# A change to a kernel

A Trainium2 kernel in Tile. Each change is traced through the code before it is run; then its result is given, and at the end why.

## The inputs

From the reference program:

~~~python
kernel_name = 'mk_cond_seq_d4_seqx_r4_36b2bd'
~~~

The reference program's inputs, by name, type and shape:

~~~text
x: float32 [64, 64, 256]
cond_256: float32 [64, 64]
L0_cond_norm_w: float32 [256, 64]
L0_cond_up_w: float32 [2048, 256]
L0_cond_down_w: float32 [256, 1024]
L1_cond_attn_gamma_w: float32 [256, 64]
L1_cond_attn_beta_w: float32 [256, 64]
L1_cond_W_q: float32 [256, 256]
L1_cond_W_k: float32 [256, 256]
L1_cond_W_v: float32 [256, 256]
L1_cond_W_o: float32 [256, 256]
L1_cond_attn_alpha_w: float32 [256, 64]
L1_cond_ffn_gamma_w: float32 [256, 64]
L1_cond_ffn_beta_w: float32 [256, 64]
L1_cond_gate_w: float32 [1024, 256]
L1_cond_hidden_w: float32 [1024, 256]
L1_cond_out_w: float32 [256, 1024]
L1_cond_out_b: float32 [256]
L1_cond_ffn_alpha_w: float32 [256, 64]
L2_cond_weight: float32 [256]
L2_cond_bias: float32 [256]
L2_cond_lin_w: float32 [256, 64]
L2_cond_lin_b: float32 [256]
L3_cond_Wd: float32 [128, 256]
L3_cond_bd: float32 [128]
L3_cond_Wu: float32 [256, 128]
L3_cond_bu: float32 [256]
L3_cond_Wdd: float32 [32768, 64]
L3_cond_bdd: float32 [32768]
L3_cond_Wdu: float32 [32768, 64]
L3_cond_bdu: float32 [32768]
~~~

## The kernel

This version passes the check below. Parts that the changes do not touch are left out, as marked.

~~~python
from contextlib import ExitStack
import concourse.bass as bass
import concourse.tile as tile
from concourse import mybir
from concourse.masks import make_identity
from concourse._compat import with_exitstack
F32 = mybir.dt.float32
F32R = mybir.dt.float32r
BF16 = mybir.dt.bfloat16
AF = mybir.ActivationFunctionType
ALU = mybir.AluOpType
AX = mybir.AxisListType
PSUM = bass.MemoryType.PSUM
DRAM = bass.MemoryType.DRAM
P = 128
NB = 64
L = 64
D = 256
NTOK = NB * L
T = 512
NBLK = NTOK // T
BB = T // L
TT = T // P
FF = 1024
BN = 128
X1 = 5
MAGIC = 12582912.0
V_NORM, V_AG, V_AB, V_AA, V_FG, V_FB, V_FA, V_LIN = range(8)
@with_exitstack
def tile_kernel(ctx: ExitStack, tc, xT, x, condT, cw, upT, downT, qkvT, woT, ghT, outT_w,
                vecs, rows, g1, g2, gb, out):
    nc = tc.nc
    const = ctx.enter_context(tc.tile_pool(name="const", bufs=1))
    wts = ctx.enter_context(tc.tile_pool(name="wts", bufs=1))
    main = ctx.enter_context(tc.tile_pool(name="main", bufs=1))
    dram = ctx.enter_context(tc.tile_pool(name="dram", bufs=1, space=DRAM))
    x1d = dram.tile([NTOK, D], F32, name="x1d")
    x2d = dram.tile([NTOK, D], F32, name="x2d")
    alphad = dram.tile([3, NB, D], F32, name="alphad")
    s1d = dram.tile([2, NB, 128, BN], F32, name="s1d")
    s2d = dram.tile([2, NB, 64, D], F32, name="s2d")
    pools = {}
    side = ExitStack()
    pools["kv"] = side.enter_context(tc.tile_pool(name="kv", bufs=1, side="right"))
    phase = ExitStack()
    pools["a"] = phase.enter_context(tc.tile_pool(name="a", bufs=1))
    pools["ps"] = phase.enter_context(tc.tile_pool(name="psa", bufs=1, space=PSUM))
    pools["tags"] = dict(mm=8)
    uid = [0]
    def bank(tag):
        uid[0] += 1
        tags = pools["tags"]
        if tag not in tags:
            tag = "mm"
        return pools["ps"].tile([P, 512], F32, tag=tag, bufs=tags[tag], name=f"{tag}_{uid[0]}")
    def banks(tag, n):
        uid[0] += 1
        return pools["ps"].tile([P, n, 512], F32, tag=tag, bufs=pools["tags"][tag], name=f"{tag}_{uid[0]}")
    def block(name):
        return main.tile([P, TT, D], F32, tag="x1", bufs=X1, name=name)
    def tok(ap, i):
        return ap[i * T:(i + 1) * T, :].rearrange("(t p) d -> p t d", p=P)
    def mm3(out, l, r, first, last):
        nc.tensor.matmul(out, lhsT=l[0], rhs=r[0], start=first, stop=False)
        nc.tensor.matmul(out, lhsT=l[0], rhs=r[1], start=False, stop=False)
        nc.tensor.matmul(out, lhsT=l[1], rhs=r[0], start=False, stop=last)
    def b3(ap):
        return ap.rearrange("p (b l) -> p b l", l=L)
    E = mybir.EngineType
# ... lines 70 to 72 left out
    ident = const.tile([P, P], F32, name="ident")
    make_identity(nc, ident)
    nhalf = const.tile([P, TT], F32, name="nhalf")
    nc.gpsimd.memset(nhalf, -0.5)
    ct = const.tile([P, NB], F32, name="ct")
    cwn = main.tile([64, D], F32, tag="st", bufs=2, name="cwn")
    nc.sync.dma_start(out=ct[0:64], in_=condT)
    nc.scalar.dma_start(out=cwn, in_=cw[:, V_NORM, :])
    gl = pools["a"].tile([P, NB], F32, name="gl")
    cv = const.tile([P, 8, 2, NB], F32, name="cv")
    vc = const.tile([P, 7, 2], F32, name="vc")
    w2 = const.tile([P, 2], F32, name="w2")
    par = const.tile([P, 2], F32, name="par")
    def bc(v, c, i, bs=slice(0, BB)):
        n = bs.stop - bs.start
        return cv[:, v, c, i * BB + bs.start:i * BB + bs.stop].unsqueeze(2).broadcast_to([P, n, L])
    def cond_vector(cwv, pb, o=0):
        for c in range(2):
            nc.tensor.matmul(pb[:, o + c * NB:o + (c + 1) * NB], lhsT=cwv[:, c * P:(c + 1) * P], rhs=ct[0:64],
                             start=True, stop=True)
        return pb[:, o:o + 2 * NB].rearrange("p (c b) -> p c b", c=2)
    def cond_norm():
        nc.vector.tensor_scalar(cv[:, V_NORM], cond_vector(cwn, bank("mm")), 1.0, None, ALU.add)
    crest = {}
    def cond_load():
        nc.sync.dma_start(out=vc, in_=vecs)
        bo = crest["bo"] = pools["a"].tile([NB, D], F32, name="bo")
        nc.sync.dma_start(out=bo, in_=rows[0:1, :].broadcast_to([NB, D]))
        cwt = crest["w"] = pools["kv"].tile([P, TT, 2, 8, 32], F32, tag="vb", bufs=2, name="cwt")[:, :2].rearrange("p a e h d -> p (a e) (h d)")
        nc.gpsimd.tensor_copy(cwt[:, 0, 0:1], gl[:, 0:1])
        nc.sync.dma_start(out=cwt[0:64], in_=cw[:, 1:5, :])
        nc.sync.dma_start(out=cwt[64:128, 0:3], in_=cw[:, 5:8, :])
    def cond_rest():
        part = const.tile([P, 1], mybir.dt.int32, name="part")
        nc.gpsimd.iota(part, pattern=[[0, 1]], base=0, channel_multiplier=1)
        pbit = const.tile([P, 1], mybir.dt.int32, name="pbit")
        nc.vector.tensor_scalar(pbit, part, 16, None, ALU.bitwise_and)
        pf = const.tile([P, 1], F32, name="pf")
        nc.vector.tensor_copy(pf, pbit)
        nc.vector.tensor_scalar(par[:, 1:2], pf, 1.0 / 16.0, None, ALU.mult)
        nc.vector.tensor_scalar(par[:, 0:1], pf, -1.0 / 16.0, 1.0, ALU.mult, ALU.add)
        nc.vector.tensor_tensor(w2, vc[:, 1, :], vc[:, 1, :], ALU.mult)
        bo = crest["bo"]
        al = main.tile([NB, 3, D], F32, tag="xn", bufs=1, name="al")
        pbs = [bank("mm") for _ in range(4)]
        cwt = crest["w"]
        for k in range(4):
            for c in range(2):
                for h in range(2 if k < 3 else 1):
                    hs = slice(64 * h, 64 * h + 64)
                    nc.tensor.matmul(pbs[h][:, (2 * k + c) * NB:(2 * k + c + 1) * NB],
                                     lhsT=cwt[hs, k, c * P:(c + 1) * P], rhs=ct[hs], start=True, stop=True)
        for h, k in ((0, V_AA - 1), (1, V_FA - 5)):
            hs = slice(64 * h, 64 * h + 64)
            nc.tensor.matmul(pbs[2 + h][:NB, :D], lhsT=ct[hs], rhs=cwt[hs, k], start=True, stop=True)
        src = [pb.rearrange("p (v c b) -> p v c b", c=2, b=NB) for pb in pbs[:2]]
        nc.vector.tensor_copy(cv[:, 1:5], src[0])
        nc.vector.tensor_copy(cv[:, 5:7], src[1][:, 0:2])
        for h in range(2):
            nc.vector.tensor_copy(al[:, h], pbs[2 + h][:NB, :D])
        th = main.tile([P, 2, NB], F32, tag="st", bufs=2, name="th")
        for c in range(2):
            nc.scalar.activation(th[:, c], src[1][:, 2, c], AF.Tanh, bias=vc[:, 3, c:c + 1])
        nc.vector.tensor_tensor(al[:, 2], al[:, 1], bo, ALU.mult)
        nc.gpsimd.dma_start(out=alphad.rearrange("v b d -> b v d"), in_=al)
        for c in range(2):
            nc.vector.tensor_scalar(th[:, c], th[:, c], vc[:, 2, c:c + 1], vc[:, 1, c:c + 1], ALU.add, ALU.mult)
            nc.vector.tensor_scalar(cv[:, V_LIN, c], th[:, c], vc[:, 2, c:c + 1], None, ALU.add)
    class Splitter:
        def __init__(self, eng, *jobs):
            self.eng = eng
            self.todo = [(hi, lo, src.rearrange("(c p) n -> p c n", p=P), c, slice(j, j + step))
                         for hi, lo, src, kc, n, step in jobs for c in range(kc) for j in range(0, n, step)]
            self.there = []
        def load(self):
            if self.todo:
                hi, lo, v, c, js = self.todo.pop(0)
                uid[0] += 1
                st = main.tile([P, 512], F32, tag="st", bufs=2, name=f"st{uid[0]}")[:, :js.stop - js.start]
                nc.sync.dma_start(out=st, in_=v[:, c, js])
                self.there.append((hi[:, c, js], lo[:, c, js], st))
        def turn(self):
            if self.there:
                hi, lo, st = self.there.pop(0)
                nc.scalar.copy(hi, st)
                self.eng.tensor_tensor(lo, st, hi.bitcast(F32), ALU.subtract)
            self.load()
    def two(pool, name, kc, n):
        return [pool.tile([P, kc, n], F32R, name=f"{name}{k}") for k in range(2)]
    qkv = two(wts, "qkv", 2, 3 * D)
    wo = two(wts, "wo", 2, D)
    def rsqrt(ss, scale, eps, name, n=TT):
        ms = main.tile([P, TT], F32, tag="ms", bufs=2, name=f"ms_{name}")
        nc.gpsimd.tensor_scalar(ms[:, :n], ss, scale, eps, ALU.mult, ALU.add)
        rs = main.tile([P, TT], F32, tag="rs", bufs=2, name=f"rs_{name}")
        nc.gpsimd.tensor_tensor(rs[:, :n], ms[:, :n], nhalf[:, :n], ALU.pow)
        return rs
    def rms(xb, name):
        ss = main.tile([P, TT], F32, tag="ss", bufs=2, name=f"ss{name}")
        for t in range(TT):
            junk = main.tile([P, D], F32, tag="junk", bufs=1, name=f"junk{name}_{t}")
            nc.scalar.activation(junk, xb[:, t], AF.Square, accum_out=ss[:, t:t + 1])
        return rsqrt(ss, 1.0 / D, 1e-6, name)
    def parts(name):
        return [main.tile([P, 2, T], F32R, tag=k, bufs=2, name=f"{k}{name}") for k in ("xh", "xl")]
    def split(hl, c, xs, eng=None):
        nc.scalar.copy(hl[0][:, c], xs)
        (eng or nc.vector).tensor_tensor(hl[1][:, c], xs, hl[0][:, c].bitcast(F32), ALU.subtract)
    def norm_tm(xb, rs, name, scalar=False):
        xn = main.tile([P, TT, D], F32, tag="xn", bufs=1, name=f"xn{name}")
        for t in range(TT):
            if scalar:
                nc.scalar.activation(xn[:, t], xb[:, t], AF.Copy, scale=rs[:, t:t + 1])
            else:
                nc.vector.tensor_scalar(xn[:, t], xb[:, t], rs[:, t:t + 1], None, ALU.mult)
        return xn, parts(name)
    def norm_turn(xn, hl, i, c, vg, vb):
        pt = bank("mm")
        for t in range(TT):
            nc.tensor.transpose(pt[:, t * P:(t + 1) * P], xn[:, t, c * P:(c + 1) * P], ident)
        uid[0] += 1
        xg = main.tile([P, T], F32, tag="xg", bufs=2, name=f"xg{uid[0]}")
        nc.vector.tensor_tensor(b3(xg), b3(pt), bc(vg, c, i), ALU.mult)
        nc.gpsimd.tensor_tensor(b3(xg), b3(xg), bc(vb, c, i), ALU.add)
        return lambda: split(hl, c, xg, nc.gpsimd)
    def norm_fm(*args):
        norm_turn(*args)()
    def load_rows(which, tag, i):
        at = pools["bc"].tile([P, TT, D], F32, tag=tag, bufs=1, name=f"rows{which}_{i}")
        for h in range(2):
            src = alphad[which, i * BB:(i + 1) * BB, :].rearrange("(t h) d -> h t d", h=2)[h:h + 1]
            nc.sync.dma_start(out=at[h * 64:(h + 1) * 64], in_=src.broadcast_to([64, TT, D]))
        return at
    GC = 512
    gen_left = [(g, sd, k) for g, sd in ((g1, s1d), (g2, s2d)) for k in range(16384 // (2 * GC))]
    gen_loaded, gen_made, gen_staged, gen_halves, gen_count = [], [], [], [], [0]
    def gen_load(after=None):
        if gen_left:
            g, sd, k = gen_left.pop(0)
            ks = slice(k * 2 * GC, (k + 1) * 2 * GC)
            uid[0] += 1
            gt = pools["a"].tile([P, 2 * GC], F32, tag="gt", bufs=4, name=f"gt{uid[0]}")
            if after is not None:
                nc.gpsimd.tensor_copy(gt[:, 0:1], after)
            nc.sync.dma_start(out=gt, in_=g[:, ks])
            gen_loaded.append((gt, sd.rearrange("s b x y -> b s (x y)")[:, :, ks]))
    def gen_make():
        if gen_loaded:
            gt, dst = gen_loaded.pop(0)
            pb = [bank("gen") for _ in range(2)]
            for s, c in ((0, 0), (1, 1), (0, 1), (1, 0)):
                h = slice(s * 64, (s + 1) * 64)
                nc.tensor.matmul(pb[s][c * 64:(c + 1) * 64], lhsT=gl[h], rhs=gt[h, c * GC:(c + 1) * GC],
                                 start=True, stop=True, tile_position=(64 * s, 64 * c))
            gen_made.append((pb, dst))
    def gen_stage():
        if gen_made:
            pb, dst = gen_made.pop(0)
            uid[0] += 1
            k = gen_count[0]
            gen_count[0] += 1
            if k == 0:
                gen_halves.append(pools["kv"].tile([P, 2, 2, GC], F32, tag="kb", bufs=2, name="stgs"))
            stg = pools["kv"].tile([P, 2, GC], F32, tag="qf", bufs=2, name=f"stg{k}") if k % 2 else gen_halves[0][:, k // 2 % 2]
            for s in range(2):
                nc.scalar.copy(stg[:, s], pb[s])
            gen_staged.append((stg, dst))
    def gen_store():
        if gen_staged:
            stg, dst = gen_staged.pop(0)
            for c in range(2):
                nc.gpsimd.dma_start(out=dst[:, :, c * GC:(c + 1) * GC], in_=stg[c * 64:(c + 1) * 64])
    def l0(hooks):
        pool = pools["a"]
        up = two(pool, "up", 2, 2 * FF)
        wq = pool.tile([P, 8, D], BF16, name="wq")
        sa = const.tile([P, 2], F32, name="sa")
        sb = const.tile([P, 4], F32, name="sb")
        wm = sb[:, 1:2]
        blk, til = {}, {}
        ups, xfs = {}, {}
        def load_up(j, queue, chunks=slice(0, 2)):
            if j not in ups:
                ups[j] = main.tile([P, 2, 512], F32, tag="x1", bufs=X1, name=f"upst{j}")
            queue.dma_start(out=ups[j][:, chunks],
                            in_=upT.rearrange("(c p) n -> p c n", p=P)[:, chunks, j * 512:(j + 1) * 512])
        def half_hi(j, c):
            nc.scalar.copy(up[0][:, c, j * 512:(j + 1) * 512], ups[j][:, c])
        def half_lo(j, c):
            js = slice(j * 512, (j + 1) * 512)
            nc.vector.tensor_tensor(up[1][:, c, js], ups[j][:, c], up[0][:, c, js].bitcast(F32), ALU.subtract)
        def ternary_load():
            wd = pools["kv"].tile([P, 8, D], F32, tag="kb", bufs=2, name="wd")
            til["wd"] = [wd[:, 4 * j:4 * j + 4] for j in range(2)]
            for j in range(2):
                nc.gpsimd.tensor_copy(wd[:, 4 * j, 0:1], ups[3][:, j, 0:1])
            for j in range(2):
                nc.sync.dma_start(out=til["wd"][j], in_=downT.rearrange("(f p) d -> p f d", p=P)[:, 4 * j:4 * j + 4, :])
        def ternary():
            for j in range(2):
                wj = main.tile([P, 4, D], F32, tag="xn", bufs=1, name=f"wj{j}")
                nc.scalar.activation(wj, til["wd"][j], AF.Abs, accum_out=sa[:, j:j + 1])
        def ternary_rest():
            wd, ones = til.pop("wd"), til.pop("ones")
            pb = bank("mm")
            nc.tensor.matmul(pb[:, 0:2], lhsT=ones, rhs=sa, start=True, stop=True)
            nc.vector.tensor_reduce(sb[:, 0:1], pb[:, 0:2], AX.X, ALU.add)
            nc.vector.tensor_scalar(sb[:, 1:2], sb[:, 0:1], 1.0 / (FF * D), 1e-5, ALU.mult, ALU.max)
            nc.vector.reciprocal(sb[:, 2:3], sb[:, 1:2])
            for j in range(2):
                wj = main.tile([P, 4, D], F32, tag="xn", bufs=1, name=f"wk{j}")
                nc.vector.tensor_scalar(wj, wd[j], sb[:, 2:3], MAGIC, ALU.mult, ALU.add)
                nc.vector.tensor_scalar(wj, wj, -MAGIC, 1.0, ALU.add, ALU.min)
                nc.vector.tensor_scalar(wq[:, 4 * j:4 * j + 4, :], wj, -1.0, None, ALU.max)
        def prep_load(i):
            xf = pool.tile([P, 2, T], F32, tag="xf", bufs=1, name=f"xf{i}")
            xt = None if i == 0 else block(f"xt{i}")
            xfs[i] = xf
            blk[i] = [xt, None, parts(f"l0_{i}"), None]
            src = xT.rearrange("(c p) t -> p c t", p=P)[:, :, i * T:(i + 1) * T]
            if i == 0:
                nc.sync.dma_start(out=xf[:, :, :T // 2], in_=src[:, :, :T // 2])
            else:
                nc.sync.dma_start(out=xf, in_=src)
                nc.sync.dma_start(out=xt, in_=tok(x, i))
        def rest_load():
            xf = xfs[0]
            ups[3] = main.tile([P, 2, 512], F32, tag="x1", bufs=X1, name="upst3")
            ups[1] = main.tile([P, 2, 512], F32, tag="x1", bufs=X1, name="upst1")
            xt = blk[0][0] = block("xt0")
            nc.gpsimd.tensor_copy(ups[3][0:64, 0, 0:1], cwn[:, 0:1])
            load_up(3, nc.sync)
            load_up(1, nc.sync)
            nc.sync.dma_start(out=xt, in_=tok(x, 0))
            nc.sync.dma_start(out=xf[:, :, T // 2:], in_=xT.rearrange("(c p) t -> p c t", p=P)[:, :, T // 2:T])
            nc.sync.dma_start(out=ct[64:128], in_=condT)
        def prep_parts(i, bs=slice(0, BB)):
            xf, hl = xfs[i], blk[i][2]
            ts = slice(bs.start * L, bs.stop * L)
            xss = []
            for c in range(2):
                xs = main.tile([P, T], F32, tag="xg", bufs=2, name=f"xs{i}_{c}_{bs.start}")[:, ts]
                nc.vector.tensor_tensor(b3(xs), b3(xf[:, c, ts]), bc(V_NORM, c, i, bs), ALU.mult)
                xss.append(xs)
            for c in range(2):
                yield
                nc.scalar.copy(hl[0][:, c, ts], xss[c])
                nc.vector.tensor_tensor(hl[1][:, c, ts], xss[c], hl[0][:, c, ts].bitcast(F32), ALU.subtract)
        def prep_scale(i):
            blk[i][1] = rms(blk[i][0], f"l0_{i}")
        def first(tiles):
            for n in tiles:
                til[n] = pool.tile([P, FF], F32, tag="h", bufs=2, name=f"h{n}")
                til[n, 0] = bank("up"), bank("up")
            for k, off in enumerate((FF, 0)):
                o = slice(off, off + 512)
                for c in range(2):
                    for x, w in ((0, 0), (0, 1), (1, 0)):
                        for n in tiles:
                            ts = slice(n % TT * P, (n % TT + 1) * P)
                            nc.tensor.matmul(til[n, 0][k], lhsT=blk[n // TT][2][x][:, c, ts], rhs=up[w][:, c, o],
                                             start=c + x + w == 0, stop=c + x == 2)
        def upper(n, ch, part=None):
            i, t = divmod(n, TT)
            xt, rs, (xh, xl), _ = blk[i]
            ts = slice(t * P, (t + 1) * P)
            if ch == 0 and part is None:
                til[n] = pool.tile([P, FF], F32, tag="h", bufs=2, name=f"h{n}")
            h = til[n]
            if part is None:
                til[n, ch] = pg, pv = bank("up"), bank("up")
                for dst, off in ((pg, FF), (pv, 0)):
                    o = slice(off + ch * 512, off + (ch + 1) * 512)
                    for c in range(2):
                        mm3(dst, (xh[:, c, ts], xl[:, c, ts]), (up[0][:, c, o], up[1][:, c, o]), c == 0, c == 1)
            pg, pv = til.pop((n, ch))
            g = pool.tile([P, 512], F32, tag="g", bufs=2, name=f"g{n}_{ch}")
            nc.scalar.activation(g, pg, AF.Gelu, scale=rs[:, t:t + 1])
            nc.vector.scalar_tensor_tensor(h[:, ch * 512:(ch + 1) * 512], pv, rs[:, t:t + 1], g,
                                           ALU.mult, ALU.mult)
        def quant(n):
            h = til[n]
            am = pool.tile([P, 4], F32, tag="am", bufs=6, name=f"am{n}")
            nc.vector.tensor_reduce(am[:, 0:1], h, AX.X, ALU.max, apply_absolute_value=True)
            nc.vector.tensor_scalar(am[:, 1:2], am[:, 0:1], 1e-5, 1.0 / 127.0, ALU.max, ALU.mult)
            nc.vector.reciprocal(am[:, 2:3], am[:, 1:2])
            nc.vector.tensor_scalar(h, h, am[:, 2:3], MAGIC, ALU.mult, ALU.add)
            q = pool.tile([P, FF], BF16, tag="q", bufs=3, name=f"q{n}")
            nc.vector.tensor_scalar(q, h, -MAGIC, 127.0, ALU.add, ALU.min)
            qt = pool.tile([P, 8, P], BF16, tag="qt", bufs=5, name=f"qt{n}")
            nc.sync.dma_start_transpose(out=qt, in_=q)
            til[n] = (am, qt)
        def lower(n):
            i, t = divmod(n, TT)
            am, qt = til.pop(n)
            if t == 0 and i > 0:
                blk[i][3] = block(f"x1_{i}")
            xt, x1 = blk[i][0], blk[i][3]
            nc.vector.tensor_scalar(am[:, 3:4], am[:, 1:2], wm, None, ALU.mult)
            py = bank("mm")
            for f in range(8):
                nc.tensor.matmul(py[:, :D], lhsT=qt[:, f, :], rhs=wq[:, f, :], start=f == 0, stop=f == 7)
            nc.vector.scalar_tensor_tensor(x1[:, t], py[:, :D], am[:, 3:4], xt[:, t], ALU.mult, ALU.add)
            if t == TT - 1:
                nc.gpsimd.dma_start(out=tok(x1d, i), in_=x1)
                del blk[i]
        def warm(n):
            pb = bank("mm")
            for _ in range(n):
                nc.tensor.transpose(pb[:, :P], ident, ident)
        for c in range(2):
            load_up(2, nc.scalar, slice(c, c + 1))
        prep_load(0)
        til["ones"] = pool.tile([P, P], F32, name="ones")
        nc.scalar.activation(sa, nhalf[:, 0:2], AF.Gelu)
        nc.gpsimd.memset(til["ones"], 1.0)
        for c in range(2):
            load_up(0, nc.scalar, slice(c, c + 1))
        rest_load()
        warm(12)
        half_hi(2, 0)
        cond_norm()
        warm(10)
        for c, _ in enumerate(prep_parts(0, slice(0, BB // 2))):
            if c == 1:
                half_hi(2, 1)
            half_lo(2, c)
        for c in range(2):
            half_hi(0, c)
            half_lo(0, c)
        first((0, 1))
        for j in (3, 1):
            for c in range(2):
                half_hi(j, c)
                half_lo(j, c)
        prep_scale(0)
        for _ in prep_parts(0, slice(BB // 2, BB)):
            pass
        upper(0, 0, "rest")
        upper(1, 0, "rest")
        nc.vector.tensor_scalar(gl, ct, 0.1, None, ALU.mult)
        ordered.close()
        ordered.enter_context(tc.manual_schedule(engines=engines))
        N = NBLK * TT
        visits = (5, 8, 11, 15, 18, 22, 25, 29)
        for n in range(N + 2):
            if n < N:
                if n > 1:
                    upper(n, 0)
                if n == 0:
                    ternary_load()
                if n in visits:
                    for _ in range(4):
                        gen_make()
                        gen_stage()
                for _ in range(0 if n == 4 else 2 if n in visits and (n + 3 in visits or n == visits[-1]) else 1):
                    gen_load(blk[0][0][:, n, 0:1] if n < 4 else None)
                    gen_store()
                upper(n, 1)
                if n == 1:
                    ternary()
                    blk[0][3] = block("x1_0")
                if n == 2:
                    ternary_rest()
                if n % TT == 0 and n // TT + 1 < NBLK:
                    prep_load(n // TT + 1)
                if n % TT == 1 and n // TT + 1 < NBLK:
                    for _ in prep_parts(n // TT + 1):
                        pass
                if n % TT == 2 and n // TT + 1 < NBLK:
                    prep_scale(n // TT + 1)
            if n == N - 1:
                quant(n)
            for hook in hooks.get(n, ()):
                hook()
            if n < N - 1:
                quant(n)
            if n > 3:
                for k in range({4: 0, N + 1: N - 1}.get(n, n - 3), {N: N - 1, N + 1: N}.get(n, n - 2)):
                    lower(k)
    ablk, units = {}, {}
    def a_start(i):
        a_load(i)
        a_begin(i)
        a_scale(i)
    def a_load(i):
        x1 = block(f"ax1_{i}")
        nc.sync.dma_start(out=x1, in_=tok(x1d, i))
        ablk[i] = dict(x1=x1)
    def a_begin(i):
        ablk[i]["rs"] = rms(ablk[i]["x1"], f"a{i}")
    def a_scale(i):
        ablk[i]["n"] = norm_tm(ablk[i]["x1"], ablk[i]["rs"], f"a{i}")
    def a_norm(i, c):
        norm_fm(*ablk[i]["n"], i, c, V_AG, V_AB)
    def a_val(i, tp):
        kv, vx = pools["kv"], pools["vx"]
        xh, xl = ablk[i]["n"][1]
        pv = bank("mm")
        for u in range(2):
            ts = slice((2 * tp + u) * P, (2 * tp + u + 1) * P)
            for c in range(2):
                mm3(pv[:, u * D:(u + 1) * D], (xh[:, c, ts], xl[:, c, ts]),
                    (qkv[0][:, c, 2 * D:], qkv[1][:, c, 2 * D:]), c == 0, c == 1)
        for e in range(2):
            nc.scalar.copy(vx[:, 2 * tp:2 * tp + 2, e, :, e * 16:(e + 1) * 16],
                           pv.rearrange("p (u e h d) -> p u e h d", u=2, e=2, d=16)[:, :, e])
        if tp == 0:
            return
        vb = kv.tile([P, TT, 2, 8, 32], F32, tag="vb", bufs=2, name=f"vb{i}")
        for e in range(2):
            for h in range(2):
                nc.sync.dma_start(out=vb[e * 64:(e + 1) * 64, :, h], in_=vx[h * 64:(h + 1) * 64, :, e])
        ablk[i]["vb"] = vb
        ablk[i]["qf"] = kv.tile([P, 2, T], F32, tag="qf", bufs=2, name=f"qf{i}")
        ablk[i]["kb"] = kv.tile([P, 2, BB, 2, L], F32, tag="kb", bufs=2, name=f"kb{i}")
    def a_qk(i, m, which):
        xh, xl = ablk[i]["n"][1]
        dst = bank("mm")
        o = slice(which * D + m * P, which * D + (m + 1) * P)
        for c in range(2):
            mm3(dst, (qkv[0][:, c, o], qkv[1][:, c, o]), (xh[:, c], xl[:, c]), c == 0, c == 1)
        if which == 0:
            nc.scalar.copy(ablk[i]["qf"][:, m], dst)
        else:
            for e in range(2):
                nc.scalar.activation(ablk[i]["kb"][:, m, :, e, :], b3(dst), AF.Copy, scale=par[:, e:e + 1])
    def a_ahead(i, k):
        [lambda: a_norm(i, 0), lambda: a_norm(i, 1), lambda: a_val(i, 0), lambda: a_val(i, 1),
         lambda: a_qk(i, 0, 1), lambda: a_qk(i, 0, 0), lambda: a_qk(i, 1, 1), lambda: a_qk(i, 1, 0)][k]()
    def a_score(w):
# ... lines 504 to 507 left out
        for u in range(2):
            for m in range(2):
                for j in range(4):
                    js = slice(32 * j, 32 * (j + 1))
                    for h in range(2):
                        b = 4 * tp + 2 * u + h
# ... lines 514 to 517 left out
        units[w] = dict(pS=pS, ex=[], pts=[], mx=pool.tile([P, 2, 32], F32, tag="mx", bufs=2, name=f"mx{w}"))
    def a_shift(w, e):
        pool, U = pools["b"], units[w]
        sv = U["pS"][:, 2 * e:2 * e + 2].rearrange("p j (a l) -> p (j a) l", l=L)
        ms = U["mx"][:, 0, 16 * e:16 * e + 16]
        nc.vector.tensor_reduce(ms, sv, AX.X, ALU.max)
        ex = pool.tile([P, 16, L], F32, tag="ex2", bufs=2, name=f"ex{w}_{e}")
        nc.vector.tensor_tensor(ex, sv, ms.unsqueeze(2).broadcast_to([P, 16, L]), ALU.subtract)
        U["ex"].append(ex)
    def a_exp(w, e):
        ex = units[w]["ex"][e]
        nc.scalar.activation(ex, ex, AF.Exp, scale=0.25)
    def a_sum(w, e):
        pool, U = pools["b"], units[w]
        nc.vector.tensor_reduce(U["mx"][:, 1, 16 * e:16 * e + 16], U["ex"][e], AX.X, ALU.add)
    def a_recip(w):
        pool, U = pools["b"], units[w]
        rz = U["rz"] = pool.tile([P, 4, 4, 2], F32, tag="rz", bufs=2, name=f"rz{w}")
        nc.vector.reciprocal(rz, U["mx"][:, 1].rearrange("p (j a h) -> p a j h", j=4, h=2))
    def a_rows(w):
        rp = units[w]["rp"] = pools["b"].tile([P, 32, 16], F32, tag="rp", bufs=1, name=f"rp{w}")
        nc.scalar.copy(rp, units[w]["rz"].rearrange("p a j h -> p (a j h)").unsqueeze(2).broadcast_to([P, 32, 16]))
    def a_turn(w, e):
        U = units[w]
        pv = U["ex"][e].rearrange("p (b h) l -> p b (h l)", h=2)
        pt = pools["b"].tile([P, 2, 512], F32, tag="pts", bufs=2, name=f"pts{w}_{e}")
        for k in range(2):
# ... lines 545 to 547 left out
            if w % 2 == 1 and k == 1:
                nc.vector.tensor_copy(pt[:, k], pT)
            else:
                nc.scalar.copy(pt[:, k], pT)
        U["pts"].append(pt)
    def a_weigh(w):
        i, tp = w // 2, w % 2
        pool = pools["b"]
        U = units.pop(w)
# ... lines 557 to 566 left out
        of = pool.tile([P, 512], F32, tag="of", bufs=1, name=f"of{w}")
        nc.scalar.copy(of, po)
        pr = bank("mm")
        for a in range(4):
            nc.tensor.transpose(pr[:, a * P:(a + 1) * P], rp[:, 8 * a:8 * a + 8].rearrange("p h d -> p (h d)"), ident)
        nc.vector.tensor_tensor(of, of, pr, ALU.mult)
        units[w, "f"] = of
    def a_parts(w):
        pool = pools["b"]
        of = units.pop((w, "f"))
        oh = pool.tile([P, 512], F32R, tag="oh", bufs=3, name=f"oh{w}")
        ol = pool.tile([P, 512], F32R, tag="ol", bufs=3, name=f"ol{w}")
        nc.scalar.copy(oh, of)
        (nc.vector if w == 2 * NBLK - 1 else nc.gpsimd).tensor_tensor(ol, of, oh.bitcast(F32), ALU.subtract)
        units[w, "o"] = (oh, ol)
    def a_project(w):
# ... lines 583 to 586 left out
        x1, at, x2 = ablk[i]["x1"], ablk[i]["at"], ablk[i]["x2"]
        py = bank("mm")
# ... lines 589 to 592 left out
        dst = x2[:, 2 * tp:2 * tp + 2]
        nc.vector.tensor_tensor(dst, py.rearrange("p (t d) -> p t d", d=D), at[:, 2 * tp:2 * tp + 2], ALU.mult)
        nc.gpsimd.tensor_tensor(dst, dst, x1[:, 2 * tp:2 * tp + 2], ALU.add)
        if tp == 1:
            nc.gpsimd.dma_start(out=tok(x2d, i), in_=x2)
            del ablk[i]
    fblk, fun = {}, {}
    KEPT = (8 * NBLK - 4, 8 * NBLK - 3)
    def f_start(i):
        f_load(i)
        f_begin(i)
        f_scale(i)
    def f_load(i):
        x2 = block(f"fx2_{i}")
        nc.sync.dma_start(out=x2, in_=tok(x2d, i))
        fblk[i] = dict(x2=x2)
    def f_begin(i):
        fblk[i]["rs"] = rms(fblk[i]["x2"], f"f{i}")
    def f_scale(i):
        fblk[i]["n"] = norm_tm(fblk[i]["x2"], fblk[i]["rs"], f"f{i}", i > 0)
    def f_norm(i, c):
        norm_fm(*fblk[i]["n"], i, c, V_FG, V_FB)
    def f_rows(i):
        fblk[i]["at"] = load_rows(1, "alpha", i)
        fblk[i]["ab"] = load_rows(2, "ab", i)
    def f_base(i):
        x2, ab = fblk[i]["x2"], fblk[i]["ab"]
        for tp in range(TT // 2):
            s = slice(2 * tp, 2 * tp + 2)
            nc.gpsimd.tensor_tensor(x2[:, s], x2[:, s], ab[:, s], ALU.add)
    def f_products(n):
        i, f = divmod(n, 8)
        gh = pools["gh"]
        xh, xl = fblk[i]["n"][1]
        pg, pv = bank("gh"), bank("gh")
        for dst, off in ((pg, 0), (pv, FF)):
            o = slice(off + f * P, off + (f + 1) * P)
            for c in range(2):
                mm3(dst, (gh[0][:, c, o], gh[1][:, c, o]), (xh[:, c], xl[:, c]), c == 0, c == 1)
        return pg, pv
    def f_inner(n):
        pg, pv = f_products(n)
        sg = main.tile([P, T], F32, tag="st", bufs=2, name=f"sg{n}")
        nc.scalar.activation(sg, pg, AF.Silu)
        nc.vector.tensor_tensor(sg, pv, sg, ALU.mult)
        return sg
    def f_keep(n):
        pg, pv = f_products(n)
        nc.scalar.copy(room[n][:, 0], pg)
        nc.vector.tensor_copy(room[n][:, 1], pv)
    def f_silu(n):
        nc.scalar.activation(room[n][:, 0], room[n][:, 0], AF.Silu)
    def f_kept(n):
        g, v = room[n][:, 0], room[n][:, 1]
        nc.vector.tensor_tensor(g, v, g, ALU.mult)
        return g
    def f_parts(n, sg):
        pool = pools["b"]
        if n in KEPT:
            if n == KEPT[0]:
                fun["kept"] = parts("kept")
            h_hi, h_lo = (k[:, n - KEPT[0]] for k in fun["kept"])
        else:
            h_hi = pool.tile([P, T], F32R, tag="oh", bufs=3, name=f"hhi{n}")
            h_lo = pool.tile([P, T], F32R, tag="ol", bufs=3, name=f"hlo{n}")
        nc.scalar.copy(h_hi, sg)
        nc.vector.tensor_tensor(h_lo, sg, h_hi.bitcast(F32), ALU.subtract)
        fun[n] = (h_hi, h_lo)
    def f_outer(n, tiles=range(TT)):
        i, f = divmod(n, 8)
        h_hi, h_lo = fun[n]
        wout = pools["wout"]
        if f == 0:
            fblk[i]["acc"] = [bank("acc") for _ in range(2)]
        acc = fblk[i]["acc"]
        for t in tiles:
            ts = slice(t * P, (t + 1) * P)
            mm3(acc[t // 2][:, (t % 2) * D:(t % 2 + 1) * D], (h_hi[:, ts], h_lo[:, ts]),
                (wout[0][:, f], wout[1][:, f]), f == 0 and t % 2 == 0, f == 7 and t % 2 == 1)
    def f_scaled(i, k):
        B = fblk[i]
        if k == 0:
            B["x3"] = block(f"x3_{i}")
            B["st"] = pools["c"].tile([P, TT, 6], F32, tag="bst", bufs=2, name=f"bst{i}")
            B["mv"] = pools["c"].tile([P, TT, 2], F32, tag="bmv", bufs=2, name=f"bmv{i}")
        s = slice(2 * k, 2 * k + 2)
        nc.vector.tensor_tensor(B["x3"][:, s], B["acc"][k].rearrange("p (t d) -> p t d", d=D), B["at"][:, s], ALU.mult)
    def f_added(i, k):
        B = fblk[i]
        s = slice(2 * k, 2 * k + 2)
        nc.vector.tensor_tensor(B["x3"][:, s], B["x3"][:, s], B["x2"][:, s], ALU.add)
    def f_stats(i, k):
        B = fblk[i]
        for t in (2 * k, 2 * k + 1):
            nc.vector.bn_stats(B["st"][:, t], B["x3"][:, t])
            nc.vector.bn_aggr(B["mv"][:, t], B["st"][:, t])
    def f_center(i, tiles, rs):
        B, n, t0 = fblk[i], len(tiles), tiles[0]
        nm = pools["c"].tile([P, TT], F32, tag="nm", bufs=2, name=f"nm{i}_{t0}")
        nc.vector.scalar_tensor_tensor(nm[:, :n], B["mv"][:, t0:t0 + n, 0], -1.0, rs[:, :n], ALU.mult, ALU.mult)
        for k, t in enumerate(tiles):
            nc.scalar.activation(B["x3"][:, t], B["x3"][:, t], AF.Identity, bias=nm[:, k:k + 1], scale=rs[:, k:k + 1])
    def f_weights(i, which):
        pool = pools["c"]
        B = fblk[i]
        B[which] = []
        for k in range(2):
            bs = slice(i * BB + 4 * k, i * BB + 4 * k + 4)
            if which == "wd":
                w = pool.tile([P, 4, 2, BN], F32, tag="wd", bufs=4, name=f"wd{i}_{k}")
                for c in range(2):
                    nc.sync.dma_start(out=w[:, :, c, :], in_=s1d[c, bs].rearrange("b d n -> d b n"))
            else:
                w = pool.tile([P, 4, D], F32, tag="wu", bufs=4, name=f"wu{i}_{k}")
                for s in range(2):
                    nc.sync.dma_start(out=w[s * 64:(s + 1) * 64], in_=s2d[s, bs].rearrange("b n d -> n b d"))
            B[which].append(w)
    def f_common(i, which, k):
        w = fblk[i][which][k]
        if which == "wd":
            w = w.rearrange("p b c n -> p b (c n)")
        row = pools["bias"][:, int(which == "wu")]
        for h in range(2):
            nc.gpsimd.tensor_tensor(w[:, 2 * h:2 * h + 2], w[:, 2 * h:2 * h + 2],
                                    row.unsqueeze(1).broadcast_to([P, 2, D]), ALU.add)
    def f_adapt(i, c):
        B = fblk[i]
        if c == 0:
            B["x4"] = pools["c"].tile([P, 2, T], F32, tag="x4", bufs=2, name=f"x4_{i}")
        pt = bank("mm")
        for t in range(TT):
            nc.tensor.transpose(pt[:, t * P:(t + 1) * P], B["x3"][:, t, c * P:(c + 1) * P], ident)
        nc.vector.scalar_tensor_tensor(b3(B["x4"][:, c]), b3(pt), w2[:, c:c + 1], bc(V_LIN, c, i),
                                       ALU.mult, ALU.add)
    def f_turn(i, k):
        B = fblk[i]
        if k == 0:
            B["x4"] = pools["c"].tile([P, 2, T], F32, tag="x4", bufs=2, name=f"x4_{i}")
# ... lines 731 to 735 left out
        H = T // 2
        for c in range(2):
            nc.vector.scalar_tensor_tensor(
                b3(B["x4"][:, c, k * H:(k + 1) * H]), b3(pt[:, c * H:(c + 1) * H]), w2[:, c:c + 1],
                cv[:, V_LIN, c, i * BB + 4 * k:i * BB + 4 * k + 4].unsqueeze(2).broadcast_to([P, 4, L]),
                ALU.mult, ALU.add)
    def f_down(i, half=None):
        B = fblk[i]
        if half in (None, 0):
            B["dn"] = pools["c"].tile([P, T], F32, tag="dn", bufs=1, name=f"dn{i}")
        b0, b1 = (0, BB) if half is None else (half * BB // 2, (half + 1) * BB // 2)
        pd = bank("mm" if half is None else "acc")
        for b in range(b0, b1):
            for c in range(2):
                for s in range(2):
                    nc.tensor.matmul(pd[s * 64:(s + 1) * 64, (b - b0) * L:(b - b0 + 1) * L],
                                     lhsT=B["wd"][b // 4][:, b % 4, c, s * 64:(s + 1) * 64],
                                     rhs=B["x4"][:, c, b * L:(b + 1) * L], start=c == 0, stop=c == 1,
                                     tile_position=(0, 64 * s))
        nc.scalar.activation(B["dn"][:, b0 * L:b1 * L], pd[:, :(b1 - b0) * L], AF.Relu, bias=vc[:, 5, 0:1])
    def f_up_products(i, half=None, between=lambda pus: None):
        B = fblk[i]
        b0, b1 = (0, BB) if half is None else (half * BB // 2, (half + 1) * BB // 2)
        pus = []
        for c in range(2):
            pu = bank("mm" if half is None else "gh")
            pus.append(pu)
            for b in range(b0, b1):
# ... lines 764 to 772 left out
    def f_up_store(i, pus, half=None, chunks=range(2)):
        B = fblk[i]
        if half in (None, 0) and chunks[0] == 0:
            B["yo"] = pools["c"].tile([P, 2, T], F32, tag="yo", bufs=1, name=f"yo{i}") if i + 1 < NBLK else \
                main.tile([P, 2, T], F32, tag="xn", bufs=1, name=f"yo{i}")
        yo, n = B["yo"], T if half is None else T // 2
        o = 0 if half is None else half * n
        for c in chunks:
            nc.vector.scalar_tensor_tensor(yo[:, c, o:o + n], pus[c][:, :n], vc[:, 4, c:c + 1], B["x4"][:, c, o:o + n],
                                           ALU.add, ALU.add)
            nc.sync.dma_start(out=out[c * P:(c + 1) * P, i * T + o:i * T + o + n], in_=yo[:, c, o:o + n])
    def f_last(i):
        B = fblk[i]
        def outer(k, steps):
            for f in steps:
                f_outer(8 * i + f, range(2 * k, 2 * k + 2))
        def root(k):
            return rsqrt(B["mv"][:, 2 * k:2 * k + 2, 1], 1.0, 1e-5, f"ln{i}_{k}", 2)
# ... lines 791 to 813 left out
    vx = pools["vx"] = pools["kv"].tile([P, TT, 2, 8, 32], F32, name="vx")
    nc.gpsimd.memset(vx, 0.0)
    splits = Splitter(nc.vector, (qkv[0], qkv[1], qkvT, 2, 3 * D, 256), (wo[0], wo[1], woT, 2, D, 256))
    hooks = {2: [cond_load], 6: [cond_rest], 7: [splits.load]}
# ... lines 818 to 821 left out
    def turn_ahead(c):
        turned.append(norm_turn(*ablk[1]["n"], 1, c, V_AG, V_AB))
# ... lines 824 to 834 left out
    fw = ctx.enter_context(tc.tile_pool(name="fw", bufs=1, reuse_waits="tile"))
    pools["b"] = pools["bc"] = ctx.enter_context(tc.tile_pool(name="b", bufs=1, reuse_waits="tile"))
    phase = ExitStack()
    pools["ps"] = phase.enter_context(tc.tile_pool(name="psb", bufs=1, space=PSUM, reuse_waits="tile"))
    pools["tags"] = dict(S=1, mm=4)
    pools["gh"] = two(fw, "gh", 2, 2 * FF)
    pools["wout"] = two(fw, "wout", 8, D)
    splits = Splitter(nc.gpsimd, (*pools["gh"], ghT, 2, 2 * FF, 512), (*pools["wout"], outT_w, 8, D, 256))
    splits.load()
    N = NBLK * 8
    W = 2 * NBLK
    def rooms():
        kv = pools["kv"]
        k0 = kv.tile([P, 2, 2, T], F32, tag="kb", bufs=2, name="keep0")
        k1 = kv.tile([P, 2, T], F32, tag="qf", bufs=2, name="keep1")
        return [k0[:, 0], k0[:, 1], k1]
    def a_norm_turn(i, c):
        if i < NBLK:
            return norm_turn(*ablk[i]["n"], i, c, V_AG, V_AB)
        return norm_turn(*fblk[0]["n"], 0, c, V_FG, V_FB)
    late = []
    for w in range(W):
        i, tp = divmod(w, 2)
        todo = [lambda k=k: a_ahead(i + 1, k) for k in ((2, 3, 4) if tp == 0 else (5, 6, 7))]
        if i + 1 == NBLK:
            if tp == 0:
                room = rooms()
            todo = [lambda: f_keep(0), lambda: f_keep(1)] if tp == 0 else [lambda: f_keep(2), lambda: a_turn(w, 0)]
            todo.append((lambda: None) if tp == 0 else (lambda: f_silu(0)))
        a_score(w)
        a_shift(w, 0)
# ... lines 866 to 910 left out
    pools["ps"] = ctx.enter_context(tc.tile_pool(name="psc", bufs=1, space=PSUM, reuse_waits="tile"))
# ... lines 912 to 936 left out
    pools["c"] = ctx.enter_context(tc.tile_pool(name="c", bufs=1, side="right", reuse_waits="tile"))
    bias = pools["bias"] = pools["c"].tile([P, 2, D], F32, name="bias")
    gbt = pools["c"].tile([P, 4, D], F32, tag="yo", bufs=1, name="gbt")
    nc.sync.dma_start(out=gbt, in_=gb)
    late = []
    for n in range(5, N):
# ... lines 943 to 954 left out
        if more and f in (5, 6):
            late = [norm_turn(*fblk[i + 1]["n"], i + 1, f - 5, V_FG, V_FB)]
        up = i - 2 if more and f == 7 else i - 2 if not more and f == 0 else -1
        if up >= 0:
            def between(pus):
                f_up_store(up, pus, chunks=range(1))
                if more:
                    f_down(i - 1)
# ... lines 963 to 967 left out
        if n > 5:
            f_outer(n - 2, range(2 if n - 2 in KEPT else TT))
        if n == 6:
            for k in range(2):
                nc.vector.scalar_tensor_tensor(bias[:, k], gbt[:, 2 * k + 1], 0.1, gbt[:, 2 * k], ALU.mult, ALU.add)
        if i > 0:
            if f == 1:
# ... lines 975 to 987 left out
        if f == 2 and i > 0:
            f_rows(i)
        if f == (6 if more else 1):
            f_weights(i, "wd")
        if f == (7 if more else 1):
            f_weights(i, "wu")
        if more and f == 7:
            f_common(i, "wd", 0)
            f_base(i)
        if i > 0 and f == 0:
            f_common(i - 1, "wd", 1)
        if i > 0 and f in (3, 4):
            f_common(i - 1, "wu", f - 3)
# ... lines 1001 to 1008 left out
def kernel(x, cond_256, L0_cond_norm_w, L0_cond_up_w, L0_cond_down_w, L1_cond_attn_gamma_w,
# ... lines 1010 to 1017 left out
    def col(v):
        v = np.asarray(v)
        if v.shape[0] == P:
            return np.stack([v, v], axis=1)
        return v.reshape(2, P).T
# ... lines 1023 to 1030 left out
    def gmat(w, n0, n1):
        wt = np.asarray(w).reshape(n0, n1, 64).transpose(2, 1, 0).reshape(64, 2, n0 * n1 // 2)
        return wt.transpose(1, 0, 2).reshape(P, n0 * n1 // 2)
# ... lines 1034 to 1047 left out
    args = {k: nc.dram_tensor(f"in_{k}", v.shape, mybir.dt.from_np(v.dtype), kind="ExternalInput").ap()
            for k, v in arrays.items()}
    args["out"] = nc.dram_tensor("out_y", (D, NTOK), F32, kind="ExternalOutput").ap()
# ... lines 1051 to 1056 left out
~~~

## The check

Each version is built for the chip and then run in the instruction-level simulator with its race detector on. The run must end, and the outputs must be finite and agree with the reference within bounds. A version can fail by a data race, a semaphore race, a deadlock, NaN or inf, wrong values, a read of memory that it has not written, or a refusal by the build. The simulator fills memory that was never written with NaN and refuses most reads of bytes that still belong to an earlier tile. Tile gives a tile its slot at its first write; tiles of one tag take their slots in the order in which the code first writes them, while other ready work may be reordered; a deadlock over slots is found when the kernel is built.

## Change 1, to the kernel above

~~~diff
--- before.py
+++ after.py
@@ -265,7 +265,7 @@
             wd = pools["kv"].tile([P, 8, D], F32, tag="kb", bufs=2, name="wd")
             til["wd"] = [wd[:, 4 * j:4 * j + 4] for j in range(2)]
             for j in range(2):
-                nc.gpsimd.tensor_copy(wd[:, 4 * j, 0:1], ups[3][:, j, 0:1])
+                nc.gpsimd.tensor_copy(wd[:, 4 * j, 0:1], ups[1][:, j, 0:1])
             for j in range(2):
                 nc.sync.dma_start(out=til["wd"][j], in_=downT.rearrange("(f p) d -> p f d", p=P)[:, 4 * j:4 * j + 4, :])
         def ternary():
@@ -291,7 +291,8 @@
             blk[i] = [xt, None, parts(f"l0_{i}"), None]
             src = xT.rearrange("(c p) t -> p c t", p=P)[:, :, i * T:(i + 1) * T]
             if i == 0:
-                nc.sync.dma_start(out=xf[:, :, :T // 2], in_=src[:, :, :T // 2])
+                for c in range(2):
+                    nc.sync.dma_start(out=xf[:, c, :T // 2], in_=src[:, c, :T // 2])
             else:
                 nc.sync.dma_start(out=xf, in_=src)
                 nc.sync.dma_start(out=xt, in_=tok(x, i))
@@ -300,10 +301,10 @@
             ups[3] = main.tile([P, 2, 512], F32, tag="x1", bufs=X1, name="upst3")
             ups[1] = main.tile([P, 2, 512], F32, tag="x1", bufs=X1, name="upst1")
             xt = blk[0][0] = block("xt0")
-            nc.gpsimd.tensor_copy(ups[3][0:64, 0, 0:1], cwn[:, 0:1])
+            nc.gpsimd.tensor_copy(ups[3][:, 0, 0:1], xf[:, 0, 0:1])
             load_up(3, nc.sync)
+            nc.sync.dma_start(out=xt, in_=tok(x, 0))
             load_up(1, nc.sync)
-            nc.sync.dma_start(out=xt, in_=tok(x, 0))
             nc.sync.dma_start(out=xf[:, :, T // 2:], in_=xT.rearrange("(c p) t -> p c t", p=P)[:, :, T // 2:T])
             nc.sync.dma_start(out=ct[64:128], in_=condT)
         def prep_parts(i, bs=slice(0, BB)):
@@ -380,12 +381,12 @@
             pb = bank("mm")
             for _ in range(n):
                 nc.tensor.transpose(pb[:, :P], ident, ident)
-        for c in range(2):
-            load_up(2, nc.scalar, slice(c, c + 1))
+        load_up(2, nc.scalar, slice(0, 1))
         prep_load(0)
         til["ones"] = pool.tile([P, P], F32, name="ones")
         nc.scalar.activation(sa, nhalf[:, 0:2], AF.Gelu)
         nc.gpsimd.memset(til["ones"], 1.0)
+        load_up(2, nc.scalar, slice(1, 2))
         for c in range(2):
             load_up(0, nc.scalar, slice(c, c + 1))
         rest_load()
@@ -393,19 +394,25 @@
         half_hi(2, 0)
         cond_norm()
         warm(10)
-        for c, _ in enumerate(prep_parts(0, slice(0, BB // 2))):
-            if c == 1:
+        for c in range(2):
+            xs = main.tile([P, T], F32, tag="xg", bufs=2, name=f"xs0_{c}_0")[:, :T // 2]
+            (xh, xl), ts = blk[0][2], slice(0, T // 2)
+            nc.vector.tensor_tensor(b3(xs), b3(xfs[0][:, c, ts]), bc(V_NORM, c, 0, slice(0, BB // 2)), ALU.mult)
+            nc.scalar.copy(xh[:, c, ts], xs)
+            half_lo(2, c)
+            nc.vector.tensor_tensor(xl[:, c, ts], xs, xh[:, c, ts].bitcast(F32), ALU.subtract)
+            if c == 0:
                 half_hi(2, 1)
-            half_lo(2, c)
         for c in range(2):
             half_hi(0, c)
             half_lo(0, c)
         first((0, 1))
         for j in (3, 1):
+            if j == 1:
+                prep_scale(0)
             for c in range(2):
                 half_hi(j, c)
                 half_lo(j, c)
-        prep_scale(0)
         for _ in prep_parts(0, slice(BB // 2, BB)):
             pass
         upper(0, 0, "rest")
@@ -426,7 +433,7 @@
                         gen_make()
                         gen_stage()
                 for _ in range(0 if n == 4 else 2 if n in visits and (n + 3 in visits or n == visits[-1]) else 1):
-                    gen_load(blk[0][0][:, n, 0:1] if n < 4 else None)
+                    gen_load(xfs[0][:, n % 2, T // 2:T // 2 + 1] if n < 4 else None)
                     gen_store()
                 upper(n, 1)
                 if n == 1:
~~~

### Trace

1. The hunks, in the diff's order.
- `ternary_load`: the copies that seed `wd` read `ups[1]` instead of `ups[3]`.
- `prep_load(0)`: the first half of `xf` is loaded by two DMAs, one per chunk `c`.
- `rest_load`: the copy that seeds `ups[3]` reads `xf[:, 0, 0:1]` on 128 partitions instead of `cwn` on 64. The load of `xt` moves ahead of `load_up(1)`.
- Start of `l0`: chunk 1 of `ups[2]` is loaded after `prep_load(0)`, the Gelu and the memset.
- The `prep_parts(0, first half)` loop is written out, with new tiles of tag `xg`.
- `prep_scale(0)` moves between the `half` passes of `j = 3` and `j = 1`.
- Main loop: `gen_load` for `n < 4` receives `xfs[0][:, n % 2, T // 2:T // 2 + 1]` instead of a column of `blk[0][0]`. This touches tag `xf` (`bufs=1`) and tag `gt` (`bufs=4`).

2. `ternary_load`. Who writes `ups[1][:, j, 0:1]`? `load_up(1, nc.sync)` in `rest_load` loads both chunks, long before `n = 0`. Does the slot survive? Tag `x1` has `X1 = 5` slots, and the first five writes are `ups[2]`, `ups[0]`, `ups[3]`, `xt0`, `ups[1]`. The sixth tile, `xt1`, is written by `prep_load(1)` at `n = 0`, after `ternary_load` in code. `ups[2]` is finished by `half_lo(2, 1)`, so a slot is available to `xt1`. This closes.

3. `prep_load(0)`. `xf[:, c, :256]` from `src[:, c, :256]` is [128, 256] on both sides, and the two chunks are disjoint and cover the old region. It closes by shapes.

4. `rest_load`. Is `xf[:, 0, 0:1]` written before the Pool copy reads it? The `c = 0` DMA of `prep_load(0)` writes column 0 on all 128 partitions, and `rest_load` follows it in code. The destination `ups[3][:, 0, 0:1]` is one column, which `load_up(3)` then overwrites, ordered as a write after a write. Source and destination are fp32 in SBUF, legal for GpSimd. `xt` and `ups[1]` only swap first writes, within the five slots. `cwn` loses one reader and is still read by `cond_norm`.

5. Start of `l0`. Is chunk 1 of `ups[2]` in place for `half_hi(2, 1)`? The second call finds `2 in ups`, reuses the tile and loads `chunks = slice(1, 2)`. It precedes `half_hi(2, 1)` in code, so the dependency is tracked.

6. The written-out loop. For `c = 0`: `xs` is a [128, 256] view, `b3` makes it [128, 4, 64], and `bc(V_NORM, 0, 0, slice(0, 4))` is [128, 4, 64]. `xh` takes the copy. `half_lo(2, 0)` needs `half_hi(2, 0)`, issued before `cond_norm()`. Then `xl` is formed and `half_hi(2, 1)` runs. For `c = 1`, `half_lo(2, 1)` finds that high half written. All four regions that `first` reads from the first half of `blk[0][2]` exist. `upper` unpacks its own `xh, xl`, so the new names disturb nothing. This closes at `(xh, xl), ts = blk[0][2], slice(0, T // 2)`.

7. `prep_scale(0)` moved. It reads `xt0`, loaded by `rest_load`, and produces `blk[0][1]`, needed first by `upper(0, 0, "rest")`, which is later. While ACT waits for `xt0`, the `j = 1` halves wait behind it, but the loads of `xt0` and `ups[1]` on sync do not depend on those halves. No cycle here.

8. `gen_load` with `xfs[0]`. Are the bytes written? Column 256 of chunks 0 and 1 is written by the second-half load in `rest_load`, so at `n = 0` the read is valid. The remaining question is how long `xf0` has to live.

9. Trips `n = 0` to `3`. At `n = 0`, `gen_load(xfs[0][:, 0, 256:257])` emits a Pool copy into the first `gt`. Later in that same trip `n % TT == 0`, so `prep_load(1)` runs: `xf = pool.tile([P, 2, T], F32, tag="xf", bufs=1, ...)`, followed by `nc.sync.dma_start(out=xf, in_=src)`. The tag has one slot, so `xf1` takes `xf0`'s bytes. `xfs[0]` still names the old tile, because only `xfs[1]` is set. At `n = 1, 2, 3`, three more Pool copies read `xf0`, all later in code than the first write of `xf1`. A tile is released only after all its accessors, so the `xf1` DMA waits for the copy at `n = 3`.

10. Does that copy wait on `xf1`? Its destination is the fourth `gt`; four slots exist, so the slot is not what blocks it. At `n = 1`, `prep_parts(1)` reads `xf1` on Vector and copies the result on Scalar. At `n = 2`, `prep_scale(1)` runs `rms(xt1)`: Squares on Scalar, then in `rsqrt` `nc.gpsimd.tensor_scalar` and `nc.gpsimd.tensor_tensor`. The copy of `n = 3` stands behind those on Pool if Pool keeps code order. The Squares stand behind the Scalar copies of `prep_parts(1)`, which need `xf1`; the `xt1` DMA also follows the `xf1` DMA on sync if sync keeps code order. So `xf1` load → `prep_parts(1)` → Squares → Pool `rsqrt` → `n = 3` copy → release of `xf0` → `xf1` load is a closed ring.

11. What would break the ring is reordering: the copies depend by data only on `xf0` and free `gt` slots, so an unordered Pool could run them early. The loop is under `ordered.enter_context(tc.manual_schedule(engines=engines))`, and the members of `engines` are in lines left out. If Pool is among them the ring is certain. The old argument `blk[0][0]` had no such ring: `xt0` is in a five-slot tag and is read until `lower(3)` anyway.

12. Weighing. The early hunks close. The one serious finding is the read of `xfs[0]` at `n = 1..3`, past the first write of its successor in a one-slot tag. Release tracking turns that into a wait on a future read rather than stale bytes, so a slot deadlock at build time is likelier than a bad read. The forecast is a deadlock, with some doubt because membership of Pool in `engines` is not visible.

Verdict before the run: it deadlocks (chance of passing: 17 in 100).

### Result

The version deadlocked.

~~~text
DeadlockException: Deadlock detected!
Tile xf1_270 (needed by I-274, InstDMACopy from kernel.py::297) is waiting for a slot of tag 'xf' of pool 'a' (bufs=1); all of that tag's slots are held by xf0_111.
Tile mm_24_429 (needed by I-436, InstMatmult from kernel.py::64) is waiting for a slot of tag 'mm' of pool 'psa' (bufs=8); all of that tag's slots are held by mm_14_328, mm_15_329, mm_17_348, mm_18_349, mm_19_365, mm_20_408, mm_21_409, mm_23_428.
If the tiles on a line above must be live at the same time, raise bufs= for their tag or give some of them another tag.
  line 1058, in kernel: with tile.TileContext(nc) as tc:
~~~

## Trying a fix

Steps 9 and 10 found it: `xf1_270` waits for `xf0_111`, tag `xf`, `bufs=1`, held by the `n = 3` gate. `mm_24_429` is the consequence: eight banks await Scalar. The gate needs a long-lived source; `ct`, whose second half follows `xf`'s on sync, stays allocated.

~~~diff
--- before.py
+++ after.py
@@ -434,5 +434,5 @@
                         gen_stage()
                 for _ in range(0 if n == 4 else 2 if n in visits and (n + 3 in visits or n == visits[-1]) else 1):
-                    gen_load(xfs[0][:, n % 2, T // 2:T // 2 + 1] if n < 4 else None)
+                    gen_load(ct[:, n:n + 1] if n < 4 else None)
                     gen_store()
                 upper(n, 1)
~~~

The last reader of `xf0` becomes `prep_parts(0, ...)`, ahead of the loop, so `xf1` gets the slot without a later Pool copy. `ct` is a const tile, both halves loaded before `gl` is formed, and each gate is [128, 1] fp32. No space is added. The remaining risk is a second fault among the moved start-up loads that the deadlock hid; the trace's shape and slot checks make that unlikely. Chance of passing: 88 in 100.

The patched version passed the check.

The pass confirms that moving the gate off `xf0` removes the slot wait; the patched version was not run on a chip. "eight banks await Scalar" is too narrow: the value banks and the bank of `ternary_rest` are read on Vector. The patch cures the fault; its gate no longer reads `xf` and waits for the loads of `ct` instead. By the code, going back to `blk[0][0]` would also do; that was not run. The other hunks were not tested one by one.

## Why change 1 failed

A tile keeps its slot until all its accessors are done, as Tile's releases depend on every accessor. With one slot, a reader coded after the next tile's first write must therefore not depend on work that needs that next tile. Before the change the gate read `blk[0][0]`, a tile of the five-slot tag `x1`, so `xf0` had no reader left inside the loop.

On a chip. The build stops while the instructions are being ordered, so no program exists and nothing reaches a chip.

The trace in hindsight. Step 9 decided it: one `xf` slot, requested at `n = 0`, while `xf0` has readers up to `n = 3`. Step 10 supplied the ring; it closes where Pool keeps code order and so does Scalar or sync, so step 11 was wrong to call it certain from Pool alone. Step 11 rested on the unseen contents of `engines`; the message shows that `xf0` was still held, which makes an ordered Pool likely, though it names no Pool instruction. Step 10 did not foresee the pile-up of `mm` banks, a consequence of the same wait. The result settles the doubt of step 12 in favour of a slot wait. The earlier hunks also stand in the patched version, which passed.

To carry over. When a change gives an old tile a later reader, find where the tile that will take its slot is first written (with `bufs=1`, the next tile of its tag). Then check whether that reader depends, by data, by a slot or by the order of an engine, on work that needs the new tile.
